# A change to a kernel

A Trainium2 kernel in raw Bass. Each change is traced through the code before it is run; then its result is given, and at the end why.

## The inputs

From the reference program:

~~~python
kernel_name = 'mk_cond_resid_d2_seqx_r4_6b2098'
_drawn_inputs = setup_inputs
def setup_inputs(seed: int=0):
    np.random.seed(seed)
    _w = jnp.asarray
    def _rec_inputs():
        import jax
        import jax.numpy as jnp
        _rk = jax.random.key(seed)
        x = -0.0003929 + 0.9999 * jax.random.normal(jax.random.fold_in(_rk, 1), (128, 64, 256), jnp.float32)
        _lenS = 64 - jax.random.randint(jax.random.fold_in(_rk, 7), (128,), 0, max(1, 64 // 4) + 1, jnp.int32)
        _lenS2 = 64 - jax.random.randint(jax.random.fold_in(_rk, 8), (128,), 0, max(1, 64 // 4) + 1, jnp.int32)
        itok_B_0_2 = jax.random.randint(jax.random.fold_in(_rk, 11), (128,), 0, 3, jnp.int32)
        condB_zX = jax.random.uniform(jax.random.fold_in(_rk, 12), (128,), jnp.float32, 0.0, 0.983423)
        condB_zY = jax.random.uniform(jax.random.fold_in(_rk, 13), (128,), jnp.float32, 0.0, 0.979075)
        condB_zR = jax.random.uniform(jax.random.fold_in(_rk, 14), (128,), jnp.float32, 0.0, 0.9968)
        return (x, itok_B_0_2, condB_zX, condB_zY, condB_zR)
    x, itok_B_0_2, condB_zX, condB_zY, condB_zR = _rec_inputs()
    def _L0_cond_setup():
        import jax, jax.numpy as jnp
        import numpy as np
        B, S, D, F, E = (8, 512, 256, 1024, 5)
        def _dense(x, wi_, wo_):
            return jax.nn.relu(x @ wi_) @ wo_
        key = jax.random.key(seed)
        ks = jax.random.split(key, 9)
        sc = 0.02
        return {'hidden_states': jax.random.normal(ks[0], (B, S, D), jnp.float32), 'type_label': jax.random.randint(ks[1], (B,), 0, E, jnp.int32), 'wi': jax.random.normal(ks[2], (E, D, F), jnp.float32) * sc, 'wo': jax.random.normal(ks[3], (E, F, D), jnp.float32) * sc, 'swi': jax.random.normal(ks[4], (2, D, F), jnp.float32) * sc, 'swo': jax.random.normal(ks[5], (2, F, D), jnp.float32) * sc, 'g1': jax.random.normal(ks[6], (3 * D, D), jnp.float32) * sc, 'g2': jax.random.normal(ks[7], (D, 3), jnp.float32) * sc}
    _L0_cond_all = _L0_cond_setup()
    _L0_cond_in = {k: v for k, v in _L0_cond_all.items() if k in ('wi', 'wo', 'swi', 'swo', 'g1', 'g2')}
    del _L0_cond_all
    def _L1_cond_setup():
        import jax, jax.numpy as jnp
        import numpy as np
        key = jax.random.key(seed)
        k1, k2, k3, k4 = jax.random.split(key, 4)
        B, H, W = (64, 256, 256)
        return {'y': jax.random.uniform(k1, (B, H, W), dtype=jnp.float32), 'zX': jax.random.uniform(k2, (B, 1), dtype=jnp.float32), 'zY': jax.random.uniform(k3, (B, 1), dtype=jnp.float32), 'zR': jax.random.uniform(k4, (B, 1), dtype=jnp.float32), 'dx': 1, 'dy': 1}
    _L1_cond_all = _L1_cond_setup()
    _L1_cond_in = {k: v for k, v in _L1_cond_all.items() if k in ()}
    del _L1_cond_all
    return {'x': x, 'itok_B_0_2': itok_B_0_2, 'condB_zX': condB_zX, 'condB_zY': condB_zY, 'condB_zR': condB_zR, 'L0_cond_wi': _L0_cond_in['wi'], 'L0_cond_wo': _L0_cond_in['wo'], 'L0_cond_swi': _L0_cond_in['swi'], 'L0_cond_swo': _L0_cond_in['swo'], 'L0_cond_g1': _L0_cond_in['g1'], 'L0_cond_g2': _L0_cond_in['g2']}
def setup_inputs(seed=0):
    import zlib
    import numpy as np
    out = dict(_drawn_inputs(seed))
    spreads = {}
    factors = {'L0_cond_g1': 8.0, 'L0_cond_g2': 8.0}
    for name, (base, spread) in spreads.items():
        noise = np.random.default_rng([zlib.crc32(name.encode()), seed]).standard_normal(out[name].shape)
        drawn = base * np.exp(spread * noise) if base else spread * noise
        out[name] = jnp.asarray(drawn.astype(out[name].dtype))
    for name, factor in factors.items():
        out[name] = (out[name] * factor).astype(out[name].dtype)
    return out
~~~

## The kernel

This version passes the check below. Parts that the changes do not touch are left out, as marked.

~~~python
from contextlib import ExitStack
import concourse.bass as bass
from concourse import mybir
F32 = mybir.dt.float32
F32R = mybir.dt.float32r
I32 = mybir.dt.int32
ALU = mybir.AluOpType
ACT = mybir.ActivationFunctionType
AX_X = mybir.AxisListType.X
NS, S, D, F, E = 128, 64, 256, 1024, 5
NC = F // 128
NBIG, NSMALL, NTINY = 13, 5, 4
NU = NBIG + NSMALL + NTINY
NSLOT = 8 * NBIG + 4 * NSMALL + 2 * NTINY
UNIT_ORDER = "BBTBBSBTBSBBTBSBSBTBSB"
UNIT_SIZE = {"B": 8, "S": 4, "T": 2}
SLOT_BASE = {"B": 0, "S": 8 * NBIG, "T": 8 * NBIG + 4 * NSMALL}
UNITS = [(SLOT_BASE[_k] + UNIT_SIZE[_k] * UNIT_ORDER[:_i].count(_k), UNIT_SIZE[_k]) for _i, _k in enumerate(UNIT_ORDER)]
NT = NS // 8
HRING = 3
NH = 4
LAG = 2
ROWS_AT = 4
WARM = 8
LAST_ORDER = (0, 3, 1, 2)
PRE, EXP, SH = "pre", "exp", "sh"
PASSES = ([(PRE, i) for i in range(2)] + [(EXP, u) for u in range(NU)] +
          [(SH, 2 * t + b) for t in range(NT) for b in range(2)])
FIRST = 2 + NU
NP = len(PASSES)
CHUNKS = [(n, c) for n in range(NP) for c in range(NC)]
G = len(CHUNKS)
def width(n):
    kind, i = PASSES[n]
    return 128 if kind == PRE else 512 if kind == SH else S * UNITS[i][1]
def blocks(n):
    return width(n) // 128
def tile_of(n):
    kind, i = PASSES[n]
    return 0 if kind == PRE else 1 + i if kind == EXP else 1 + NU + i // 2
def block_order(n):
    return LAST_ORDER if n == NP - 1 else range(blocks(n))
ACC = {}
for _n in range(NP):
    for _j in block_order(_n):
        ACC[_n, _j] = len(ACC) + 1
def acc_before(n, j):
    return max([ACC[m, j] for m in range(n) if (m, j) in ACC], default=0)
def tile_parts(n, c):
    if n == 1 and c in (4, 5):
        return [(1, c - 4)]
    return [(2, c // 6)] if n == 2 and c in (3, 6) else []
T_ORDER = ["counts"]
# ... lines 54 to 67 left out
T_AT = {key: i + 1 for i, key in enumerate(T_ORDER)}
XT_ORDER = [key for key in T_ORDER if isinstance(key, tuple)]
XT_AT = {key: i + 1 for i, key in enumerate(XT_ORDER)}
def next_tile(n, c):
    if c != (3 if n < FIRST - 1 else 4) or n < 3 or n >= NP - 2 or (n >= FIRST and PASSES[n][1] % 2 == 0):
        return None
    return tile_of(n) + 1
XZ_AT = {}
for _n, _c in CHUNKS:
    if next_tile(_n, _c) is not None:
        XZ_AT[next_tile(_n, _c)] = len(XZ_AT) + 1
LAST_PASS = {tile_of(n): n for n in range(NP)}
FIRST_CUTS = {(0, 4): [(0, 0)], (0, 5): [(0, 2)], (0, 6): [(0, 1)], (0, 7): [(0, 3)], (1, 3): [(2, 0)], (1, 6): [(2, 2)],
# ... lines 81 to 95 left out
def low_parts_at(n, c):
    if n < 2:
        return cuts_at(n, c)
    return cuts_at(n, c - 1) if c else cuts_at(n - 1, NC - 1) if n > 2 else []
CUT_ORDER = [k for n, c in CHUNKS for k in cuts_at(n, c)]
CUT_HI = {k: i + 1 for i, k in enumerate(CUT_ORDER)}
CUT_LO = CUT_HI
def slots_of(u):
    return UNITS[u]
class Tally:
    def __init__(self, sem):
        self.sem = sem
        self.n = 0
    def up(self, k=1):
        self.n += k
        return self.sem, k
def cond_resid_program(nc, x, itok, zx, zy, zr, wi, wo, swi, swo, g1, g2, out):
    eo_d = nc.dram_tensor("eo_scratch", (NS + NSLOT, S, D), F32, kind="Internal").ap()
    ctx = ExitStack()
    with ctx:
        def sb(name, shape, dt=F32, c=ctx):
            return c.enter_context(nc.sbuf_tensor(name, shape, dt))
        def sem(name):
            return ctx.enter_context(nc.semaphore(name))
        SWH = [sb(f"swh{i}", [128, 2, F], F32R) for i in range(2)]
        SWL = [sb(f"swl{i}", [128, 2, F], F32R) for i in range(2)]
        SWO = [sb(f"swo{i}", [128, NC, 2 * D], F32R) for i in range(2)]
        HH = sb("hh", [128, NH, 512], F32R)
        HL = sb("hl", [128, NH, 512], F32R)
        XH = [sb(f"xh{i}", [128, 1024], F32R) for i in range(2)]
        XL = [sb(f"xl{i}", [128, 1024], F32R) for i in range(2)]
        XF = sb("xf", [128, 2, 128])
        XS = [sb(f"xs{i}", [128, 4, D]) for i in range(2)]
        EO = [sb(f"eo{i}", [128, 4, D]) for i in range(2)]
        XZ = sb("xz", [128, 1024])
        HF = XZ[:, 0:512].rearrange("p (g n) -> p g n", g=NH)
# ... lines 132 to 134 left out
        ones = sb("ones", [128, 128])
        rowi = sb("rowi", [128, NSLOT])
        b8 = sb("b8", [128, 128])
        outdef = sb("outdef", [1, NSLOT])
        pid = sb("pid", [128, 3], I32)
        pidf = sb("pidf", [128, 3])
# ... lines 141 to 148 left out
        picked = sb("picked", [128, 7])
        msel = sb("msel", [128, NSLOT])
        rowf = sb("rowf", [1, 2, NSLOT])
        tab = sb("tab", [1, 3, NSLOT], I32)
        gT = sb("gT", [128, 6, 128])
        g2s = sb("g2s", [128, 2, 3])
        sm = sb("sm", [128, 12])
        vals = sb("vals", [128, 6])
        WB = sb("wb", [128, 6, NT])
        NZ = sb("nz", [128, NT])
        C2 = sb("c2", [128, NT])
        with ExitStack() as early:
            EWH = [sb(f"ewh{i}", [128, 2, F], F32R, early) for i in range(2)]
            EWL = [sb(f"ewl{i}", [128, 2, F], F32R, early) for i in range(2)]
            EWO = [sb(f"ewo{i}", [128, NC, 2 * D], F32R, early) for i in range(2)]
            RW = [sb(f"rw{i}", [128, 1024], F32, early) for i in range(4)]
        EI = [sb(f"ei{i}", [128, 4, D]) for i in range(2)]
        Y = [sb(f"y{i}", [128, 6, D]) for i in range(2)]
        SS = sb("ss", [128, 4, D])
        QQ = sb("qq", [128, 4, D])
        OT = [sb(f"ot{i}", [128, 4, D]) for i in range(2)]
# ... lines 170 to 175 left out
        hbank = [ctx.enter_context(nc.psum_tensor(f"hbank{i}", [128, 512], F32)) for i in range(HRING)]
        tbank = ctx.enter_context(nc.psum_tensor("tbank", [128, 512], F32))
        acc = [ctx.enter_context(nc.psum_tensor(f"acc{i}", [128, 512], F32)) for i in range(4)]
# ... lines 179 to 181 left out
        h_used = sem("h_used")
        acc_done = sem("acc_done")
        acc_hi = sem("acc_hi")
        acc_free = sem("acc_free")
        t_prod = sem("t_prod")
        t_hi = sem("t_hi")
        t_free = sem("t_free")
        x0_prod = sem("x0_prod")
        x0_done = sem("x0_done")
        w_in = [[sem(f"w_in{i}{p}") for p in range(4)] for i in range(2)]
        u_in = [sem(f"u_in{p}") for p in range(4)]
        w_hi = sem("w_hi")
        w_lo = sem("w_lo")
        xb_in = [sem(f"xb_in{i}") for i in range(2)]
        xz_done = sem("xz_done")
        xt_hi = sem("xt_hi")
        xt_lo = sem("xt_lo")
        x_in = [sem(f"x_in{i}") for i in range(2)]
        eo_out = [sem(f"eo_out{i}") for i in range(2)]
        last_out = sem("last_out")
        dve_seq = sem("dve_seq")
        quad = sem("quad")
        gate_exp = sem("gate_exp")
        consts = sem("consts")
        lapx = sem("lapx")
        itok_in = sem("itok_in")
        z_in = sem("z_in")
        g_in = sem("g_in")
        e0_in = sem("e0_in")
        ei_in = [sem(f"ei_in{i}") for i in range(2)]
        halo_in = [sem(f"halo_in{i}") for i in range(2)]
        o_out = [sem(f"o_out{i}") for i in range(2)]
        XB = RW[0:2]
        def unit_cols(a, k, w):
            return a[:, 0:2 * w].rearrange("p (g k n) -> p g k n", g=2, k=2)[:, :, k, :]
        def unit_rows(u, b, g):
            k = slots_of(u)[1]
            if k == 2:
                return slice(64 * g + 32 * b, 64 * g + 32 * b + 32), slice(0, 1)
            return slice(32 * (b % 4), 32 * (b % 4) + 32), slice(b // 4, 4, 2) if k == 8 else slice(0, 2)
        def tile_cols(a, k):
            return a[:].rearrange("p (j k n) -> p j k n", j=4, k=2)[:, :, k, :]
        def col(a):
            return a.rearrange("(p a) -> p a", a=1)
        def weights(n):
            kind, i = PASSES[n]
            if kind == EXP:
                return EWH[i % 2], EWL[i % 2], EWO[i % 2]
            return SWH[i % 2], SWL[i % 2], SWO[i % 2]
        def weight_set(n):
            kind, i = PASSES[n]
            return 2 + i if kind == EXP else i % 2
        def raw(ws, p):
            flat = (QQ, OT[0], EO[1], EO[0])[p][:].rearrange("q j d -> q (j d)") if ws == 1 else RW[p][:]
            return flat.rearrange("q (k f) -> q k f", k=2) if p < 2 else flat.rearrange("q (c d) -> q c d", c=4)
        def cut_parts(ws, p):
            wh, wl, woc = weights(ws)
            if p < 2:
                return wh[:, :, p * 512:(p + 1) * 512], wl[:, :, p * 512:(p + 1) * 512]
            cs = slice((p - 2) * 4, (p - 1) * 4)
            return woc[:, cs, 0:D], woc[:, cs, D:2 * D]
        def cut_done(ws, p):
            return w_lo, CUT_LO[ws, p]
        def piece_src(a, b, p):
            return a[:, :, p * 512:(p + 1) * 512] if p < 2 else b[:, (p - 2) * 4:(p - 1) * 4, :]
        def h_free(g):
            n, c = CHUNKS[g]
            if c == NC - 1:
                return acc_done, ACC[n, list(block_order(n))[-1]]
            return h_used, g + 1 - n
        def inner(t):
            return Y[t % 2][:, 1:5, :]
        def out_rows(a, t):
            return a[8 * t:8 * t + 8, :, :].rearrange("b (p j) d -> (b p) (j d)", j=4)
        x_slot = [0, 0]
        X_VAL = {}
        for tile in range(1 + NU + NT):
            x_slot[tile % 2] += 16 * (slots_of(tile - 1)[1] * (1 if tile <= 2 else 4) if 1 <= tile <= NU else 1)
            X_VAL[tile] = x_slot[tile % 2]
        def stores(u):
            return [(b, g) for b in range(slots_of(u)[1]) for g in ((0, 1) if slots_of(u)[1] == 2 else (None,))]
        def store_ends(u, b, g, v):
            ps, js = unit_rows(u, b, g or 0)
            to = eo_d[bass.ds(v, 1), :, :].rearrange("a (r g) d -> (a r) g d", g=2)
            return to if g is None else to[:, g:g + 1, :], EO[u % 2][ps, js, :]
        st_slot = [0, 0]
        ST_VAL = {}
        for u in range(NU):
            st_slot[u % 2] += 16 * len(stores(u)) // (2 if u == NU - 1 else 1)
            ST_VAL[u] = st_slot[u % 2]
        AT = {}
        block = ctx.enter_context(nc.Block())
        @block.vector
        def _(e):
            V = Tally(dve_seq)
            def T(i):
                return tmp[:, i:i + 1]
            e.memset(cols[:, 1:2], 1.0).then_inc(*V.up())
# ... lines 280 to 298 left out
            AT["oneh"] = V.n
            e.wait_ge(t_prod, T_AT["counts"])
            e.tensor_copy(ci[:, 4, :], tbank[:, 0:E]).then_inc(*V.up())
            e.wait_ge(dve_seq, V.n)
            e.tensor_scalar(ci[:, 5, :], tbank[:, E:2 * E], 1.0, None, ALU.add).then_inc(t_free, 1)
            e.wait_ge(x0_prod, 1)
            e.tensor_copy(XF[:].rearrange("p k n -> p (k n)"), acc[1][:, 0:256]).then_inc(x0_done, 1)
            e.wait_ge(t_free, T_AT["counts"])
            for a in range(3):
                e.tensor_scalar(ci[:, a, :], ci[:, 5, :], 3 - a, None, ALU.logical_shift_right).then_inc(*V.up())
# ... lines 309 to 316 left out
            def first_units():
# ... lines 318 to 328 left out
                e.tensor_scalar(T(4), T(3), 4.0, None, ALU.mult).then_inc(*V.up())
                e.tensor_scalar(alone, alone, -1.0, float(NSLOT // 2 - 1), ALU.mult, ALU.add).then_inc(*V.up())
                e.wait_ge(dve_seq, V.n)
                e.tensor_scalar(base, tbl[:, 12, :], T(4), None, ALU.add).then_inc(*V.up())
# ... lines 333 to 340 left out
            def own_pair():
                e.wait_ge(dve_seq, V.n)
                e.scalar_tensor_tensor(T(5), my_base, pair, my_alone, ALU.add, ALU.subtract).then_inc(*V.up())
                e.scalar_tensor_tensor(T(6), pair, my_big, my_shift, ALU.is_lt, ALU.mult).then_inc(*V.up())
                e.scalar_tensor_tensor(T(7), pair, -2.0, rank, ALU.mult, ALU.add).then_inc(*V.up())
                e.wait_ge(dve_seq, V.n)
                e.scalar_tensor_tensor(T(8), pair, my_small, T(5), ALU.is_lt, ALU.mult).then_inc(*V.up())
                e.wait_ge(dve_seq, V.n)
                e.scalar_tensor_tensor(T(9), T(8), T(6), my_alone, ALU.add, ALU.add).then_inc(*V.up())
            def own_slot():
                e.wait_ge(dve_seq, V.n)
                e.scalar_tensor_tensor(T(10), T(9), 2.0, T(7), ALU.mult, ALU.add).then_inc(*V.up())
                e.wait_ge(dve_seq, V.n)
                e.tensor_scalar(msel[:], rowi[:], T(10), None, ALU.is_equal).then_inc(*V.up())
                AT["msel"] = V.n
            def slot_table():
                e.wait_ge(t_prod, T_AT["rows"])
                e.tensor_copy(rowf[:].rearrange("p a n -> p (a n)"), tbank[0:1, 0:2 * NSLOT]).then_inc(*V.up())
                e.tensor_copy(tab[:, 2, :], tbank[0:1, 2 * NSLOT:3 * NSLOT]).then_inc(t_free, 1)
                e.wait_ge(dve_seq, V.n)
                e.tensor_copy(tab[:, 0, :], rowf[:, 0, :]).then_inc(*V.up())
                AT["samples"] = V.n
                e.wait_ge(consts, 7)
                e.scalar_tensor_tensor(rowf[:, 1, :], rowf[:, 1, :], 0.5, outdef[:],
                                       ALU.is_lt, ALU.mult).then_inc(*V.up())
                e.wait_ge(dve_seq, V.n)
                e.tensor_tensor(tab[:, 1, :], rowf[:, 0, :], rowf[:, 1, :], ALU.add).then_inc(*V.up())
                AT["targets"] = V.n
            def tile_low(tile, k):
                e.wait_ge(t_hi, XT_AT[tile, k])
                e.tensor_tensor(unit_cols(XL[tile % 2], k, 512), tbank[:].rearrange("p (g n) -> p g n", g=2),
                                unit_cols(XH[tile % 2], k, 512).bitcast(F32), ALU.subtract).then_inc(t_free, 1)
            def turn_tile(tile):
                if XZ_AT[tile] > 1:
                    e.wait_ge(xt_lo, XZ_AT[tile] - 1)
                if tile <= NU:
                    w = S * UNITS[tile - 1][1]
                    e.wait_ge(x_in[tile % 2], X_VAL[tile])
                    e.transpose(XZ[:, 0:2 * w], XS[tile % 2][:].rearrange("p j d -> p (j d)")[:, 0:2 * w]) \
                        .then_inc(xz_done, 1)
                    return
                t = tile - 1 - NU
                e.wait_ge(xb_in[t % 2], 256 * (t // 2 + 1))
                e.transpose(XZ[:], XB[t % 2][:]).then_inc(xz_done, 1)
            def tile_low_whole(tile):
                w = width(LAST_PASS[tile])
                e.wait_ge(xt_hi, XZ_AT[tile])
                e.tensor_tensor(XL[tile % 2][:, 0:2 * w], XZ[:, 0:2 * w], XH[tile % 2][:, 0:2 * w].bitcast(F32),
                                ALU.subtract).then_inc(xt_lo, 1)
            def gate_masks():
                e.tensor_scalar(mask16[:], rowi[:, 0:NT], pidf[:, 2:3], None, ALU.is_equal).then_inc(*V.up())
                e.tensor_scalar(selb[:], b8[:], pidf[:, 1:2], None, ALU.is_equal).then_inc(*V.up())
                e.wait_ge(z_in, 48)
                e.wait_ge(dve_seq, V.n)
                for a in range(3, 6):
                    e.tensor_scalar(wx[:, a, :], mask16[:], vals[:, a:a + 1], None, ALU.mult).then_inc(*V.up())
            def gate_softmax():
                e.wait_ge(t_prod, T_AT["logits"])
                e.tensor_copy(sm[:, 0:3], tbank[:, 0:3]).then_inc(t_free, 1)
                e.wait_ge(t_free, T_AT["logits"])
                e.tensor_reduce(sm[:, 3:4], sm[:, 0:3], AX_X, ALU.max).then_inc(*V.up())
                e.wait_ge(dve_seq, V.n)
# ... lines 403 to 414 left out
            def gate_spread():
                e.wait_ge(t_prod, T_AT["spread"])
                e.tensor_copy(WB[:].rearrange("p a t -> p (a t)"), tbank[:, 0:6 * NT]).then_inc(t_free, 1)
                e.wait_ge(t_free, T_AT["spread"])
                e.tensor_scalar(NZ[:], WB[:, 5, :], -1.0, None, ALU.mult).then_inc(*V.up())
                e.tensor_tensor(C2[:], WB[:, 3, :], WB[:, 4, :], ALU.add).then_inc(*V.up())
                e.wait_ge(dve_seq, V.n)
                e.tensor_scalar(C2[:], C2[:], -2.0, 1.0, ALU.mult, ALU.add).then_inc(*V.up())
                e.wait_ge(dve_seq, V.n)
                e.tensor_tensor(C2[:], C2[:], WB[:, 5, :], ALU.add).then_inc(*V.up())
                AT["wb"] = V.n
# ... lines 426 to 438 left out
            def evacuate(n):
                kind, i = PASSES[n]
                if kind == PRE:
                    e.wait_ge(acc_done, ACC[n, 0])
                    e.tensor_copy(S01[:, i, :], acc[0][:, 0:D]).then_inc(acc_free, 1)
                    return
                for j in block_order(n):
                    e.wait_ge(acc_hi, ACC[n, j] - 2)
                    if kind == EXP:
                        dst = EO[i % 2][:, j, :]
                        e.tensor_tensor(dst, acc[j][:, D:2 * D], dst, ALU.add).then_inc(acc_free, 1)
                    else:
                        t, b = i // 2, i % 2
                        dst = EO[b][:, j, :]
                        e.scalar_tensor_tensor(dst, acc[j][:, D:2 * D], WB[:, 1 + b, t:t + 1], dst,
                                               ALU.mult, ALU.add).then_inc(acc_free, 1)
                    if n == NP - 1:
                        y = inner(NT - 1)[:, j, :]
                        e.wait_ge(acc_free, ACC[n, j])
                        e.wait_ge(dve_seq, V.n)
                        e.tensor_tensor(y, y, EO[1][:, j, :], ALU.add).then_inc(*V.up())
                        AT["last", j] = V.n
            def cut_low(ws, p):
                hi, lo = cut_parts(ws, p)
                if (ws, p) == (3, 0):
                    e.wait_ge(*cut_done(1, 1))
                e.wait_ge(w_hi, CUT_HI[ws, p])
                e.tensor_tensor(lo, raw(ws, p), hi.bitcast(F32), ALU.subtract).then_inc(w_lo, 1)
            def residual(t):
                tile = 1 + NU + t
                e.wait_ge(ei_in[t % 2], 16 * (t // 2 + 1))
                e.wait_ge(x_in[tile % 2], X_VAL[tile])
                e.wait_ge(dve_seq, V.n)
                e.scalar_tensor_tensor(inner(t), EI[t % 2][:], WB[:, 0, t:t + 1], XS[tile % 2][:],
                                       ALU.mult, ALU.add).then_inc(*V.up())
                AT["residual", t] = V.n
            def add_shared(t, b):
                n = FIRST + 2 * t + b
                e.wait_ge(acc_free, ACC[n, 3])
                e.wait_ge(dve_seq, V.n)
                e.tensor_tensor(inner(t), inner(t), EO[b][:], ALU.add).then_inc(*V.up())
                AT["shared", t, b] = V.n
            def lap_x(t):
                y = inner(t)
                e.wait_ge(dve_seq, V.n)
                e.tensor_tensor(SS[:, :, 1:D - 1], y[:, :, 0:D - 2], y[:, :, 2:D], ALU.add).then_inc(*V.up())
                e.tensor_scalar(SS[:, :, 0:D:D - 1], y[:, :, 1:D:D - 3], 2.0, None, ALU.mult).then_inc(*V.up())
            def react(t):
                e.wait_ge(quad, t + 1)
                e.wait_ge(dve_seq, V.n)
                e.tensor_tensor(QQ[:], QQ[:], inner(t), ALU.mult).then_inc(*V.up())
            def add_x(t):
                e.wait_ge(dve_seq, V.n)
                e.scalar_tensor_tensor(QQ[:], SS[:], WB[:, 3, t:t + 1], QQ[:], ALU.mult,
                                       ALU.add).then_inc(*V.up())
            def lap_y(t):
                y = Y[t % 2]
                e.wait_ge(halo_in[t % 2], 96 * (t // 2 + 1))
                e.wait_ge(dve_seq, V.n)
                e.tensor_tensor(SS[:], y[:, 0:4, :], y[:, 2:6, :], ALU.add).then_inc(*V.up())
            def result(t):
                if t >= 2:
                    e.wait_ge(o_out[t % 2], 16 * (t // 2))
                e.wait_ge(dve_seq, V.n)
                e.scalar_tensor_tensor(OT[t % 2][:], SS[:], WB[:, 4, t:t + 1], QQ[:], ALU.mult,
                                       ALU.add).then_inc(*V.up())
                AT["result", t] = V.n
# ... lines 506 to 522 left out
            for g in range(G + LAG):
# ... lines 524 to 533 left out
                if (n, c) == (2, 2):
                    e.wait_ge(t_prod, T_AT["gate s"])
                    e.tensor_copy(gT[:, 2:6, :].rearrange("p a n -> p (a n)"), tbank[:]).then_inc(t_free, 1)
                if (n, c) == (FIRST, 3):
                    gate_masks()
                if (n, c) == (FIRST, 6):
                    e.wait_ge(t_prod, T_AT["gate e"])
                    e.tensor_copy(gT[:, 0:2, :].rearrange("p a n -> p (a n)"), tbank[:, 0:256]).then_inc(t_free, 1)
                if (n, c) == (FIRST, 7):
                    e.wait_ge(t_prod, T_AT["hidden"])
                    e.tensor_scalar(z1[:].rearrange("p a n -> p (a n)"), tbank[:, 0:256], 0.0, None,
                                    ALU.max).then_inc(t_free, 1)
# ... lines 546 to 583 left out
        def _(e):
# ... lines 585 to 589 left out
            e.matmul(tbank[:, 0:E], ltri[:], oneh[:], start=True, stop=True)
            e.matmul(tbank[:, E:2 * E], ones[:], oneh[:], start=True, stop=True).then_inc(t_prod, 1)
            e.wait_ge(consts, 5)
            e.wait_ge(x_in[0], X_VAL[0])
            e.transpose(acc[1][:, 0:128], XS[0][:, 0, 0:128], ident[:])
            e.transpose(acc[1][:, 128:256], XS[0][:, 0, 128:256], ident[:]).then_inc(x0_prod, 1)
            def slot_rows():
                e.wait_ge(t_free, T_AT["rows"] - 1)
                e.wait_ge(dve_seq, AT["msel"])
                for a in range(2):
                    e.matmul(tbank[0:1, a * NSLOT:(a + 1) * NSLOT], cols[:, a:a + 1], msel[:], start=True, stop=True)
                e.matmul(tbank[0:1, 2 * NSLOT:3 * NSLOT], cols[:, 2:3], msel[:], start=True,
                         stop=True).then_inc(t_prod, 1)
            def transposes(tile, k):
                src = XS[tile % 2]
                e.wait_ge(t_free, T_AT[tile, k] - 1)
                e.wait_ge(x_in[tile % 2], X_VAL[tile])
                for j in range(3):
                    e.transpose(tbank[:, j * 128:(j + 1) * 128], src[:, j, k * 128:(k + 1) * 128], ident[:])
                e.transpose(tbank[:, 384:512], src[:, 3, k * 128:(k + 1) * 128], ident[:]).then_inc(t_prod, 1)
            def gate_hidden():
                e.wait_ge(t_free, T_AT["hidden"] - 1)
                e.wait_ge(g_in, 32)
                for m in range(2):
                    for k in range(6):
                        i = e.matmul(tbank[:, m * 128:(m + 1) * 128], g1s[:, k, m * 128:(m + 1) * 128], gT[:, k, :],
                                     start=(k == 0), stop=(k == 5))
                i.then_inc(t_prod, 1)
            def first_product(g):
                n, c = CHUNKS[g]
# ... lines 620 to 634 left out
                if PASSES[n][0] == EXP:
                    xh, xl = ([unit_cols(a[tile % 2], k, w) for k in range(2)] for a in (XH, XL))
                    to = bank[:, 0:w].rearrange("p (g n) -> p g n", g=2)
                    if c == 0 and tile <= 2:
                        e.wait_ge(t_free, T_AT[tile, 1])
                    elif c == 0:
                        e.wait_ge(xt_lo, XZ_AT[tile])
                else:
                    xh, xl = ([tile_cols(a[tile % 2], k) for k in range(2)] for a in (XH, XL))
                    to = bank[:].rearrange("p (j n) -> p j n", j=4)
                    if c == 0:
                        e.wait_ge(xt_lo, XZ_AT[tile])
                if c % 4 == 0:
                    e.wait_ge(*cut_done(weight_set(n), c // 4))
# ... lines 649 to 654 left out
            def second_product(g):
# ... lines 656 to 658 left out
                if PASSES[n][0] == PRE:
                    if c == 0 and n > 0:
                        e.wait_ge(acc_free, acc_before(n, 0))
                    if c % 4 == 0:
                        e.wait_ge(w_in[n][2 + c // 4], 16)
# ... lines 664 to 670 left out
                for j in order:
                    js = slice(j * 128, (j + 1) * 128)
                    if c == 0 and acc_before(n, j):
                        e.wait_ge(acc_free, acc_before(n, j))
                    e.matmul(acc[j][:, 0:2 * D], HH[:, g % NH, js], woc[:, c, :], start=(c == 0), stop=False)
                    m = e.matmul(acc[j][:, D:2 * D], HL[:, g % NH, js], woc[:, c, 0:D], start=False, stop=last)
# ... lines 677 to 680 left out
            for g in range(G + LAG):
# ... lines 682 to 687 left out
                if (n, c) == (2, 2):
                    e.wait_ge(t_free, T_AT["gate s"] - 1)
                    e.wait_ge(acc_free, ACC[1, 0])
                    for a in range(2):
                        for k in range(2):
                            i = e.transpose(tbank[:, (2 * a + k) * 128:(2 * a + k + 1) * 128],
                                            S01[:, a, k * 128:(k + 1) * 128], ident[:])
                    i.then_inc(t_prod, 1)
                if (n, c) == (FIRST, 6):
                    e.wait_ge(t_free, T_AT["gate e"] - 1)
                    e.wait_ge(e0_in, 16)
                    e.transpose(tbank[:, 0:128], E0[:, 0:128], ident[:])
                    e.transpose(tbank[:, 128:256], E0[:, 128:256], ident[:]).then_inc(t_prod, 1)
                if (n, c) == (FIRST, 7):
                    gate_hidden()
                if (n, c) == (FIRST + 1, 0):
                    e.wait_ge(t_free, T_AT["logits"] - 1)
                    e.matmul(tbank[:, 0:3], z1[:, 0, :], g2s[:, 0, :], start=True, stop=False)
                    e.matmul(tbank[:, 0:3], z1[:, 1, :], g2s[:, 1, :], start=False, stop=True).then_inc(t_prod, 1)
                if (n, c) == (FIRST + 1, 1):
                    e.wait_ge(t_free, T_AT["spread"] - 1)
                    e.wait_ge(dve_seq, AT["gates"])
                    e.matmul(tbank[:, 0:6 * NT], selb[:], wx[:].rearrange("p a t -> p (a t)"), start=True,
                             stop=True).then_inc(t_prod, 1)
                if g < G:
                    first_product(g)
# ... lines 714 to 716 left out
        def _(e):
            regs = [e.alloc_register(f"first{k}") for k in range(4)]
            e.dma_start(itk[:], col(itok)).then_inc(itok_in, 16)
            def tile_high(tile, k):
                e.wait_ge(t_prod, T_AT[tile, k])
                e.activation(unit_cols(XH[tile % 2], k, 512), tbank[:].rearrange("p (g n) -> p g n", g=2),
                             ACT.Copy).then_inc(t_hi, 1)
            def tile_high_whole(tile):
                w = width(LAST_PASS[tile])
                e.wait_ge(xz_done, XZ_AT[tile])
                e.wait_ge(h_prod, (LAST_PASS[tile - 2] + 1) * NC)
                e.activation(XH[tile % 2][:, 0:2 * w], XZ[:, 0:2 * w], ACT.Copy).then_inc(xt_hi, 1)
            def hidden_high(g):
                n, c = CHUNKS[g]
                w = width(n)
                e.wait_ge(h_prod, g + 1)
                if g >= 2 * NC + NH:
                    e.wait_ge(*h_free(g - NH))
                e.activation(HH[:, g % NH, 0:w], hbank[g % HRING][:, 0:w], ACT.Relu).then_inc(h_hi, 1)
            def evacuate(n):
                kind, i = PASSES[n]
                for j in block_order(n):
                    if kind == EXP:
                        if j == 0 and i < 2:
                            e.wait_ge(*cut_done(1, 3 - i))
                        if j == 0 and i >= 2:
                            e.wait_ge(eo_out[i % 2], ST_VAL[i - 2])
                        e.wait_ge(acc_done, ACC[n, j])
                        e.activation(EO[i % 2][:, j, :], acc[j][:, 0:D], ACT.Copy).then_inc(acc_hi, 1)
                        continue
                    t, b = i // 2, i % 2
                    if j == 0 and t == 0:
                        e.wait_ge(eo_out[b], ST_VAL[NU - 1 if (NU - 1) % 2 == b else NU - 2])
                        e.wait_ge(last_out, 8 * slots_of(NU - 1)[1])
                        e.wait_ge(t_free, T_AT["spread"])
                    if j == 0 and t >= 1:
                        e.wait_ge(dve_seq, AT["shared", t - 1, b])
                    e.wait_ge(acc_done, ACC[n, j])
                    e.activation(EO[b][:, j, :], acc[j][:, 0:D], ACT.Copy,
                                 scale=WB[:, 1 + b, t:t + 1]).then_inc(acc_hi, 1)
            def cut_high(ws, p):
                if ws < 2:
                    e.wait_ge(w_in[ws][p], 16)
                else:
                    e.wait_ge(u_in[p], 16 * (ws - 1))
                    if ws >= 4:
                        e.wait_ge(acc_done, ACC[ws - 2, blocks(ws - 2) - 1])
                e.activation(cut_parts(ws, p)[0], raw(ws, p), ACT.Copy).then_inc(w_hi, 1)
            def first_samples():
                e.wait_ge(t_free, T_AT["rows"])
                e.wait_ge(dve_seq, AT["samples"])
                for b in range(1, 8, 2):
                    e.reg_load(regs[b // 2], tab[0:1, 0, b:b + 1])
                    v = e.snap(regs[b // 2], min_val=0, max_val=NS - 1)
                    ps, js = unit_rows(0, b, 0)
                    e.dma_start(XS[1][ps, js, :], x[bass.ds(v, 1), :, :].rearrange("a (r g) d -> (a r) g d", g=2)) \
                        .then_inc(x_in[1], 16)
            def quadratic(t):
                e.wait_ge(dve_seq, AT["shared", t, 1])
                if t == 0:
                    e.wait_ge(dve_seq, AT["wb"])
                if t >= 1:
                    e.wait_ge(dve_seq, AT["result", t - 1])
                e.activation(QQ[:], inner(t), ACT.Identity, scale=NZ[:, t:t + 1], bias=C2[:, t:t + 1]).then_inc(quad, 1)
# ... lines 781 to 808 left out
        def _(e):
            reg = e.alloc_register("expert")
            e.iota(pid[:, 0:1], [[1, 1]], base=0, channel_multiplier=1).then_inc(consts, 1)
            e.memset(ones[:], 1.0).then_inc(consts, 1)
            e.iota(rowi[:], [[1, NSLOT]], base=0, channel_multiplier=0,
                   allow_small_or_imprecise_dtypes=True).then_inc(consts, 1)
            e.wait_ge(consts, 3)
# ... lines 816 to 819 left out
            e.iota(b8[:], [[1, 8], [0, 16]], base=0, channel_multiplier=0,
                   allow_small_or_imprecise_dtypes=True).then_inc(consts, 1)
            e.iota(outdef[:], [[1, NSLOT]], base=NS, channel_multiplier=0,
                   allow_small_or_imprecise_dtypes=True).then_inc(consts, 1)
            def load_unit(u, pieces):
                ws = 2 + u
                e.reg_load(reg, tab[0:1, 2, slots_of(u)[0]:slots_of(u)[0] + 1])
                v = e.snap(reg, min_val=0, max_val=E - 1)
                a = wi[bass.ds(v, 1), :, :].rearrange("a (k p) f -> p (a k) f", p=128)
                b = wo[bass.ds(v, 1), :, :].rearrange("a (c p) d -> p (a c) d", p=128)
                for p in pieces:
                    e.wait_ge(*cut_done(0 if ws == 2 else ws - 1, p))
                    if ws == 2:
                        if p:
                            e.wait_ge(x_in[1], X_VAL[1])
                        g = 3 if p in (0, 2) else 7
                        if p < 2:
                            e.wait_ge(h_prod, g + 1)
                        else:
                            e.wait_ge(*h_free(g))
                    e.dma_start(raw(ws, p), piece_src(a, b, p)).then_inc(u_in[p], 16)
            e.wait_ge(t_free, T_AT["rows"])
            e.wait_ge(dve_seq, AT["samples"])
            load_unit(0, (0, 2, 1))
            load_unit(0, (3,))
            targets = [e.alloc_register(f"target{k}") for k in range(4)]
            def store_unit(u, part=1):
                s0, k = slots_of(u)
                e.wait_ge(acc_free, ACC[2 + u, blocks(2 + u) - 1])
                for i, (b, g) in enumerate(stores(u)[::part]):
                    e.reg_load(targets[i % 4], tab[0:1, 1, s0 + b:s0 + b + 1])
                    v = e.snap(targets[i % 4], min_val=0, max_val=NS + NSLOT - 1)
                    to, of = store_ends(u, b, g, v)
                    e.dma_start(to, of).then_inc(eo_out[u % 2], 16)
            e.wait_ge(dve_seq, AT["targets"])
            for u in range(1, NU):
                load_unit(u, (0, 2))
                if u >= 3:
                    store_unit(u - 3)
                load_unit(u, (1, 3))
            store_unit(NU - 3)
            store_unit(NU - 2)
            store_unit(NU - 1, 2)
            t = NT - 1
            for j in LAST_ORDER:
                y = inner(t)[:, j, :]
                e.wait_ge(dve_seq, AT["last", j])
                e.wait_ge(dve_seq, AT["result", t - 1])
                e.tensor_tensor(SS[:, j, 1:D - 1], y[:, 0:D - 2], y[:, 2:D], ALU.add).then_inc(lapx, 1)
                e.tensor_tensor(SS[:, j, 0:D:D - 1], y[:, 1:D:D - 3], y[:, 1:D:D - 3], ALU.add).then_inc(lapx, 1)
        @block.sync
        def _(e):
            regs = [e.alloc_register(f"sample{k}") for k in range(4)]
            def table_value(row, slot, k, hi):
                e.reg_load(regs[k], tab[0:1, row, slot:slot + 1])
                return e.snap(regs[k], min_val=0, max_val=hi)
            def load_unit_x(u, part=None):
                tile = 1 + u
                s0, k = slots_of(u)
                if tile == 2:
                    e.wait_ge(x0_prod, 1)
                    e.wait_ge(x_in[1], X_VAL[1])
                if tile in (3, 4):
                    e.wait_ge(t_prod, T_AT[tile - 2, 1])
                if tile >= 5:
                    e.wait_ge(xz_done, XZ_AT[tile - 2])
                to = XS[tile % 2][:].rearrange("p j d -> p (j d)")[:, 0:128 * k].rearrange("p (c b n) -> p c b n", c=4, b=k)
                for b in part or range(k):
                    v = table_value(0, s0 + b, b % 4, NS - 1)
                    sample = x[bass.ds(v, 1), :, :]
                    if tile <= 2:
                        ps, js = unit_rows(u, b, 0)
                        e.dma_start(XS[tile % 2][ps, js, :], sample.rearrange("a (r g) d -> (a r) g d", g=2)) \
                            .then_inc(x_in[tile % 2], 16)
                        continue
                    rows = sample.rearrange("a (r g) (k d) -> (a r) (g k) d", g=2, k=2)
                    for q in range(4):
                        qs = slice(32 * q, 32 * q + 32)
                        e.dma_start(to[qs, :, b, :], rows[:, :, qs]).then_inc(x_in[tile % 2], 16)
            def store_last():
                u = NU - 1
                s0, k = slots_of(u)
                e.wait_ge(acc_free, ACC[2 + u, blocks(2 + u) - 1])
                for i, (b, g) in enumerate(stores(u)[1::2]):
                    v = table_value(1, s0 + b, i % 4, NS + NSLOT - 1)
                    to, of = store_ends(u, b, g, v)
                    e.dma_start(to, of).then_inc(last_out, 16)
            def load_tile_x(t):
                tile = 1 + NU + t
                if t < 2:
                    e.wait_ge(xz_done, XZ_AT[tile - 2])
                else:
                    e.wait_ge(dve_seq, AT["residual", t - 2])
                e.dma_start(XS[tile % 2][:].rearrange("p j d -> p (j d)"), out_rows(x, t)).then_inc(x_in[tile % 2], 16)
            def load_tile_blocks(t):
                if t == 0:
                    e.wait_ge(*cut_done(1 + NU, 0))
                if t == 1:
                    e.wait_ge(*cut_done(1 + NU, 1))
                if t >= 2:
                    e.wait_ge(xz_done, XZ_AT[NU + t - 1])
                to = XB[t % 2][:].rearrange("p (j n) -> p j n", n=128)
                for q in range(4):
                    rows = x[8 * t + 2 * q:8 * t + 2 * q + 2, :, :].rearrange("b (m j) (k d) -> (b m) (j k) d", j=4, k=2)
                    for a in range(4):
                        e.dma_start(to[32 * a:32 * a + 32, :, 32 * q:32 * q + 32],
                                    rows[:, :, 32 * a:32 * a + 32]).then_inc(xb_in[t % 2], 16)
            def load_tile_eo(t):
                if t >= 2:
                    e.wait_ge(dve_seq, AT["residual", t - 2])
                e.dma_start(EI[t % 2][:].rearrange("p j d -> p (j d)"), out_rows(eo_d, t)).then_inc(ei_in[t % 2], 16)
            def shifted(t):
                y = Y[t % 2]
                for a, b in ((0, 112), (112, 127)):
                    e.dma_start(y[a + 1:b + 1, 0, :], y[a:b, 4, :]).then_inc(halo_in[t % 2], 16)
                    e.dma_start(y[a:b, 5, :], y[a + 1:b + 1, 1, :]).then_inc(halo_in[t % 2], 16)
            def halos(t):
                e.wait_ge(dve_seq, AT["shared", t, 1])
                shifted(t)
            def reflected(t):
                y = Y[t % 2]
                e.wait_ge(halo_in[t % 2], 96 * (t // 2) + 64)
                e.dma_start(y[0:128:16, 0, :], y[0:128:16, 2, :]).then_inc(halo_in[t % 2], 16)
                e.dma_start(y[15:128:16, 5, :], y[15:128:16, 3, :]).then_inc(halo_in[t % 2], 16)
            e.dma_start(XS[0][:, 0, :], x[:, 0, :]).then_inc(x_in[0], 16)
            for i in range(2):
                for p in (0, 2, 1, 3):
                    src = piece_src(swi[i].rearrange("(k p) f -> p k f", p=128),
                                    swo[i].rearrange("(c p) d -> p c d", p=128), p)
                    e.dma_start(raw(i, p), src).then_inc(w_in[i][p], 16)
            e.wait_ge(t_free, T_AT["rows"])
            e.wait_ge(dve_seq, AT["samples"])
            load_unit_x(0, range(0, 8, 2))
            load_unit_x(1)
            for a, z in enumerate((zx, zy, zr)):
                e.dma_start(vals[:, 3 + a:4 + a], col(z)).then_inc(z_in, 16)
            e.dma_start(g2s[:], g2.rearrange("(k p) d -> p k d", p=128)).then_inc(g_in, 16)
            e.wait_ge(dve_seq, AT["targets"])
            for u in range(NU):
                if u + 2 < NU:
                    load_unit_x(u + 2)
                elif u + 2 == NU:
                    load_tile_x(0)
                if u == NU - 1:
                    load_tile_blocks(0)
            store_last()
            e.wait_ge(eo_out[0], ST_VAL[NU - 1 if NU % 2 else NU - 2])
            e.wait_ge(eo_out[1], ST_VAL[NU - 2 if NU % 2 else NU - 1])
            e.wait_ge(last_out, 8 * slots_of(NU - 1)[1])
            e.dma_start(E0[:], eo_d[0:NS, 0, :]).then_inc(e0_in, 16)
            e.dma_start(g1s[:], g1.rearrange("(k p) d -> p k d", p=128)).then_inc(g_in, 16)
            load_tile_eo(0)
            load_tile_x(1)
            load_tile_blocks(1)
            load_tile_eo(1)
            for t in range(1, NT):
                halos(t - 1)
                reflected(t - 1)
                if t + 1 < NT:
                    load_tile_blocks(t + 1)
                    load_tile_x(t + 1)
                    load_tile_eo(t + 1)
                e.wait_ge(dve_seq, AT["result", t - 1])
                e.dma_start(out_rows(out, t - 1),
# ... lines 984 to 996 left out
_INS = ["x", "itok_B_0_2", "condB_zX", "condB_zY", "condB_zR", "L0_cond_wi", "L0_cond_wo", "L0_cond_swi",
        "L0_cond_swo", "L0_cond_g1", "L0_cond_g2"]
def kernel(**inputs):
# ... lines 1000 to 1004 left out
    for name in _INS:
        a = np.ascontiguousarray(inputs[name])
        arrays[f"in_{name}"] = a
        args.append(nc.dram_tensor(f"in_{name}", a.shape, mybir.dt.from_np(a.dtype), kind="ExternalInput").ap())
    args.append(nc.dram_tensor("out_0", (NS, S, D), F32, kind="ExternalOutput").ap())
# ... lines 1010 to 1013 left out
~~~

## The check

Each version is built for the chip and then run in the instruction-level simulator with its race detector on. The run must end, and the outputs must be finite and agree with the reference within bounds. A version can fail by a data race, a semaphore race, a deadlock, NaN or inf, wrong values, a read of memory that it has not written, or a refusal by the build. The simulator fills memory that was never written with NaN and refuses most reads of bytes that still belong to an earlier tile.

## Change 1, to the kernel above

~~~diff
--- before.py
+++ after.py
@@ -197,6 +197,7 @@
         xt_hi = sem("xt_hi")
         xt_lo = sem("xt_lo")
         x_in = [sem(f"x_in{i}") for i in range(2)]
+        xu_in = [sem(f"xu_in{i}") for i in range(2)]
         eo_out = [sem(f"eo_out{i}") for i in range(2)]
         last_out = sem("last_out")
         dve_seq = sem("dve_seq")
@@ -256,8 +257,13 @@
         x_slot = [0, 0]
         X_VAL = {}
         for tile in range(1 + NU + NT):
-            x_slot[tile % 2] += 16 * (slots_of(tile - 1)[1] * (1 if tile <= 2 else 4) if 1 <= tile <= NU else 1)
+            x_slot[tile % 2] += 16 * (slots_of(tile - 1)[1] if 1 <= tile <= 2 else 0 if 3 <= tile <= NU else 1)
             X_VAL[tile] = x_slot[tile % 2]
+        u_slot = [0, 0]
+        XU_VAL = {}
+        for tile in range(3, 1 + NU):
+            u_slot[tile % 2] += 16 * slots_of(tile - 1)[1]
+            XU_VAL[tile] = u_slot[tile % 2]
         def stores(u):
             return [(b, g) for b in range(slots_of(u)[1]) for g in ((0, 1) if slots_of(u)[1] == 2 else (None,))]
         def store_ends(u, b, g, v):
@@ -375,7 +381,7 @@
                     e.wait_ge(xt_lo, XZ_AT[tile] - 1)
                 if tile <= NU:
                     w = S * UNITS[tile - 1][1]
-                    e.wait_ge(x_in[tile % 2], X_VAL[tile])
+                    e.wait_ge(xu_in[tile % 2], XU_VAL[tile])
                     e.transpose(XZ[:, 0:2 * w], XS[tile % 2][:].rearrange("p j d -> p (j d)")[:, 0:2 * w]) \
                         .then_inc(xz_done, 1)
                     return
@@ -842,24 +848,34 @@
             e.wait_ge(dve_seq, AT["samples"])
             load_unit(0, (0, 2, 1))
             load_unit(0, (3,))
-            targets = [e.alloc_register(f"target{k}") for k in range(4)]
-            def store_unit(u, part=1):
+            regs = [e.alloc_register(f"row{k}") for k in range(4)]
+            def load_blocks(u):
+                tile = 1 + u
                 s0, k = slots_of(u)
-                e.wait_ge(acc_free, ACC[2 + u, blocks(2 + u) - 1])
-                for i, (b, g) in enumerate(stores(u)[::part]):
-                    e.reg_load(targets[i % 4], tab[0:1, 1, s0 + b:s0 + b + 1])
-                    v = e.snap(targets[i % 4], min_val=0, max_val=NS + NSLOT - 1)
-                    to, of = store_ends(u, b, g, v)
-                    e.dma_start(to, of).then_inc(eo_out[u % 2], 16)
+                if tile <= 4:
+                    e.wait_ge(t_prod, T_AT[tile - 2, 1])
+                else:
+                    e.wait_ge(xz_done, XZ_AT[tile - 2])
+                to = XS[tile % 2][:].rearrange("p j d -> p (j d)")[:, 0:128 * k] \
+                    .rearrange("p (c b n) -> p c b n", c=4, b=k)
+                for b in range(k):
+                    e.reg_load(regs[b % 4], tab[0:1, 0, s0 + b:s0 + b + 1])
+                    v = e.snap(regs[b % 4], min_val=0, max_val=NS - 1)
+                    rows = x[bass.ds(v, 1), :, :].rearrange("a r (k q n) -> q (a r k) n", k=2, q=4)
+                    e.dma_start(to[:, :, b, :], rows).then_inc(xu_in[tile % 2], 16)
+            for u in range(1, NU):
+                load_unit(u, (0, 2, 1, 3))
+                if u + 1 < NU:
+                    load_blocks(u + 1)
+            u = NU - 1
+            s0, k = slots_of(u)
             e.wait_ge(dve_seq, AT["targets"])
-            for u in range(1, NU):
-                load_unit(u, (0, 2))
-                if u >= 3:
-                    store_unit(u - 3)
-                load_unit(u, (1, 3))
-            store_unit(NU - 3)
-            store_unit(NU - 2)
-            store_unit(NU - 1, 2)
+            e.wait_ge(acc_free, ACC[2 + u, blocks(2 + u) - 1])
+            for i, (b, g) in enumerate(stores(u)[1::2]):
+                e.reg_load(regs[i % 4], tab[0:1, 1, s0 + b:s0 + b + 1])
+                v = e.snap(regs[i % 4], min_val=0, max_val=NS + NSLOT - 1)
+                to, of = store_ends(u, b, g, v)
+                e.dma_start(to, of).then_inc(last_out, 16)
             t = NT - 1
             for j in LAST_ORDER:
                 y = inner(t)[:, j, :]
@@ -879,31 +895,19 @@
                 if tile == 2:
                     e.wait_ge(x0_prod, 1)
                     e.wait_ge(x_in[1], X_VAL[1])
-                if tile in (3, 4):
-                    e.wait_ge(t_prod, T_AT[tile - 2, 1])
-                if tile >= 5:
-                    e.wait_ge(xz_done, XZ_AT[tile - 2])
-                to = XS[tile % 2][:].rearrange("p j d -> p (j d)")[:, 0:128 * k].rearrange("p (c b n) -> p c b n", c=4, b=k)
                 for b in part or range(k):
                     v = table_value(0, s0 + b, b % 4, NS - 1)
-                    sample = x[bass.ds(v, 1), :, :]
-                    if tile <= 2:
-                        ps, js = unit_rows(u, b, 0)
-                        e.dma_start(XS[tile % 2][ps, js, :], sample.rearrange("a (r g) d -> (a r) g d", g=2)) \
-                            .then_inc(x_in[tile % 2], 16)
-                        continue
-                    rows = sample.rearrange("a (r g) (k d) -> (a r) (g k) d", g=2, k=2)
-                    for q in range(4):
-                        qs = slice(32 * q, 32 * q + 32)
-                        e.dma_start(to[qs, :, b, :], rows[:, :, qs]).then_inc(x_in[tile % 2], 16)
-            def store_last():
-                u = NU - 1
+                    ps, js = unit_rows(u, b, 0)
+                    e.dma_start(XS[tile % 2][ps, js, :],
+                                x[bass.ds(v, 1), :, :].rearrange("a (r g) d -> (a r) g d", g=2)) \
+                        .then_inc(x_in[tile % 2], 16)
+            def store_unit(u, part=1):
                 s0, k = slots_of(u)
                 e.wait_ge(acc_free, ACC[2 + u, blocks(2 + u) - 1])
-                for i, (b, g) in enumerate(stores(u)[1::2]):
+                for i, (b, g) in enumerate(stores(u)[::part]):
                     v = table_value(1, s0 + b, i % 4, NS + NSLOT - 1)
                     to, of = store_ends(u, b, g, v)
-                    e.dma_start(to, of).then_inc(last_out, 16)
+                    e.dma_start(to, of).then_inc(eo_out[u % 2], 16)
             def load_tile_x(t):
                 tile = 1 + NU + t
                 if t < 2:
@@ -955,14 +959,13 @@
                 e.dma_start(vals[:, 3 + a:4 + a], col(z)).then_inc(z_in, 16)
             e.dma_start(g2s[:], g2.rearrange("(k p) d -> p k d", p=128)).then_inc(g_in, 16)
             e.wait_ge(dve_seq, AT["targets"])
-            for u in range(NU):
-                if u + 2 < NU:
-                    load_unit_x(u + 2)
-                elif u + 2 == NU:
+            for u in range(NU - 1):
+                if u == NU - 3:
                     load_tile_x(0)
-                if u == NU - 1:
+                if u == NU - 2:
                     load_tile_blocks(0)
-            store_last()
+                store_unit(u)
+            store_unit(NU - 1, 2)
             e.wait_ge(eo_out[0], ST_VAL[NU - 1 if NU % 2 else NU - 2])
             e.wait_ge(eo_out[1], ST_VAL[NU - 2 if NU % 2 else NU - 1])
             e.wait_ge(last_out, 8 * slots_of(NU - 1)[1])
~~~

### Trace

1. Hunks in order.
   - New semaphores `xu_in[0..1]`.
   - `X_VAL` now counts tiles 0 to 2 and tiles above `NU`; `XU_VAL` counts tiles 3 to 22 at 16 per slot.
   - `turn_tile` waits `xu_in` for unit tiles.
   - Pool queue: the `store_unit` calls go; `load_blocks` fills `XS` for units 2 to 21 with one DMA per sample; Pool takes over the odd half of the last unit's stores (`last_out`).
   - Sync queue: `load_unit_x` keeps only tiles 1 and 2; `store_unit` arrives (`eo_out`); `store_last` goes.
   - Sync main loop: stores 0 to 20, with `load_tile_x(0)` at u=19 and `load_tile_blocks(0)` at u=20.

2. Constants. NU = 22, FIRST = 24, and unit u is pass n = u+2 with tile u+1. The order string begins B B T and ends B, so units 0, 1 and 21 have 8 slots.

3. Semaphore counts.
   - `X_VAL`: tile 0 gives 16 in slot 0. Tile 1 gives 128 in slot 1, and tile 2 gives 144 in slot 0. Tiles 3 to 22 add 0. Tile 23 gives 144 in slot 1, and tile 24 gives 160 in slot 0.
   - Actual increments: `x_in[1]` gets eight DMAs for tile 1 (four from sync, four from `first_samples`), then one for tile 23, which is 144.
   - `XU_VAL`: tile 3 (unit 2, T) gives 32 in slot 1, matching two DMAs. Tile 4 (unit 3, B) gives 128 in slot 0. Tile 5 (unit 4, B) gives 160 in slot 1. Each agrees with `for b in range(k)` at 16 per DMA.

4. Is the data layout of the single DMA the same? The old form put `x[v, 2r+g, 128k+32q+n]` at partition 32q+r, block c = 2g+k, column n. The new source `"a r (k q n) -> q (a r k) n"` has shape [4, 128, 32]. The merge is legal: row step 256 is twice k step 128, giving one step of 128, count 128. Source position (q, m, n) reads row m//2, half m%2. The destination `to[:, :, b, :]` is [128, 4, 32]. Taken in element order, 4p+c = 128q+m with p = 32q+r gives m = 4r+c, so the row is 2r+c//2 and the half is c%2. That is the old mapping, for partition 0 as for partition 127 (q=3, r=31, c=3: m=127, row 63, half 1).

5. Is the operand pair legal? Both sides hold 16384 elements, but they split them as [4,128,32] and [128,4,32]. Every printed older DMA uses equal shapes, so no line here shows the unequal form accepted. The Trainium skill (DMA: Bandwidth & Descriptors) takes each access pattern's slowest dimension separately and picks an engine count dividing both, and it reports DRAM copies with differently split sides. That supports differing splits at the hardware level, while a builder check on shapes remains unknown. The destination steps partitions only in dim 0, so that page's later-dimension partition warning does not apply. Innermost runs are 32 floats on both sides, about 512 descriptors a DMA. This stays an open risk, not a finding.

6. Overwriting `XS`. Tile 3 goes into `XS[1]` after `t_prod` reaches `T_AT[1, 1]`, and PE waited `x_in[1]` before those transposes, so tile 1's loads and reads are both over. Tile 4 uses `T_AT[2, 1]` the same way. Tile 5 waits `xz_done` at `XZ_AT[3]` = 1, and the DVE transpose behind it waited for all 32 of `xu_in[1]`. Two loads therefore never share one `xu_in` value in flight. At the other end, tile 22 waits tile 20's transpose. `load_tile_x(0)` waits `XZ_AT[21]` before reusing `XS[1]`, and `load_tile_x(1)` waits `XZ_AT[22]`.

7. Pool order as a deadlock question. `load_blocks(u+1)` now sits behind all four pieces of `load_unit(u)`, each waiting for a cut of weight set u+1.
   - First trip, u=1: cuts of set 2 are set in passes 0 and 1 by the printed part of `FIRST_CUTS`, then tile 3 loads; it is turned at pass 3, chunk 3.
   - Middle trip, u=10: needs set 11's cuts. `cut_high` makes them wait for `acc_done` of pass 9, so they run around pass 10. Tile 12 follows, with `xz_done` of tile 10 coming from pass 10, chunk 3. Tile 12 is needed at pass 12, chunk 3.
   - Last trip with blocks, u=20: set 21's cuts, then tile 22, turned at pass 22.

   The exact cut chunks lie in `cuts_at`, partly left out. Cuts around pass u need only tiles already requested by earlier trips. No cycle shows.

8. Sync order as a deadlock question. `evacuate` of unit i waits `eo_out[i%2]` for unit i-2. Store 18 is issued before `load_tile_x(0)`, so unit 20 can drain. `load_tile_x(0)` waits for tile 21's turn in pass 21, which depends on Pool and not on store 19. `load_tile_blocks(0)` waits `cut_done(23, 0)`, made around pass 22. Unit 21 needs store 19, issued before it. Store 20 comes after it, and only later shared work needs that. `turn_tile(23)` at pass 23, chunk 4 finds `xb_in[0]` at 256 reachable, since 16 DMAs are issued before store 20.

9. Store contents and counts. Sync reads `tab` row 1 after `dve_seq` reaches `AT["targets"]`, printed before its loop. Pool reads row 0 after `AT["samples"]`, and row 1 only after its own new `targets` wait. `store_unit` waits `acc_free` for the last block before reading `EO`. The last unit splits 4 and 4: `[::2]` on sync adds 64 to `eo_out[1]`, matching the halved `ST_VAL`, and `[1::2]` on Pool adds 64 to `last_out`, matching 8*8. Store u+2 follows an ACT write of the same buffer that waited for store u, so `eo_out` has no mixed increments.

10. Waits removed with `store_last`. `EI` and `Y` reuse the early weight space, and `load_tile_eo(0)` reads rows of `eo_d` that unit 21's stores may write, so sync needs pass 23 finished before it. `store_unit(NU - 1, 2)` supplies the same `acc_free` wait on sync. E0's read of `eo_d` remains behind both `eo_out` waits and `last_out`. Pool's final `SS` writes remain behind `AT["last", j]`.

11. Neighbours and names. Pool's DMAs of weights and blocks target different buffers (`RW` and `XS`). The Pool register count is unchanged, one plus four, and `snap` follows each load. `xu_in` adds two semaphores; the full number in use cannot be formed, since some declarations are left out.

12. Weighing. No race, miscount or cycle follows from the printed lines. The riskiest new access is Pool's write of `XS[tile % 2]`, closed by `xz_done` at `XZ_AT[tile - 2]` and by `T_AT[tile - 2, 1]` for tiles 3 and 4. The remaining doubt is the builder's view of the unequal DMA shapes, which would show as a refusal. The forecast is a pass.

Verdict before the run: it passes the check (chance of passing: 71 in 100).

### Result

The version passed the check.

## Why change 1 passed

A near version deadlocked:

~~~text
DeadlockException: Deadlock detected!
simulate(): machine quiescent with 45 timeline(s) still parked — deadlock:
  core 0 I-13629: parked on SemWait { wait: SyncWait { sync_type: semaphore, id: 128, ant_name: Some("xz_done"), wait_mode: sem_ge_imm, wait_value: Some(1), wait_reg: None }, receive_overhead_ns: 0 }
  core 0 I-15061: parked on SemWait { wait: SyncWait { sync_type: semaphore, id: 125, ant_name: Some("w_lo"), wait_mode: sem_ge_imm, wait_value: Some(17), wait_reg: None }, receive_overhead_ns: 8 }
[cut]
~~~

From that version to this one (the hunks that bear on the fault; 2 others are left out):

~~~diff
--- before.py
+++ after.py
@@ -257,6 +258,11 @@
         X_VAL = {}
         for tile in range(1 + NU + NT):
-            x_slot[tile % 2] += 16 * (slots_of(tile - 1)[1] * (1 if tile <= 2 else 4) if 1 <= tile <= NU else 1)
+            x_slot[tile % 2] += 16 * (slots_of(tile - 1)[1] if 1 <= tile <= 2 else 0 if 3 <= tile <= NU else 1)
             X_VAL[tile] = x_slot[tile % 2]
+        u_slot = [0, 0]
+        XU_VAL = {}
+        for tile in range(3, 1 + NU):
+            u_slot[tile % 2] += 16 * slots_of(tile - 1)[1]
+            XU_VAL[tile] = u_slot[tile % 2]
         def stores(u):
             return [(b, g) for b in range(slots_of(u)[1]) for g in ((0, 1) if slots_of(u)[1] == 2 else (None,))]
@@ -376,5 +382,5 @@
                 if tile <= NU:
                     w = S * UNITS[tile - 1][1]
-                    e.wait_ge(x_in[tile % 2], X_VAL[tile])
+                    e.wait_ge(xu_in[tile % 2], XU_VAL[tile])
                     e.transpose(XZ[:, 0:2 * w], XS[tile % 2][:].rearrange("p j d -> p (j d)")[:, 0:2 * w]) \
                         .then_inc(xz_done, 1)
@@ -843,22 +849,32 @@
             load_unit(0, (0, 2, 1))
             load_unit(0, (3,))
-            targets = [e.alloc_register(f"target{k}") for k in range(4)]
-            def store_unit(u, part=1):
+            regs = [e.alloc_register(f"row{k}") for k in range(4)]
+            def load_blocks(u):
+                tile = 1 + u
                 s0, k = slots_of(u)
-                e.wait_ge(acc_free, ACC[2 + u, blocks(2 + u) - 1])
-                for i, (b, g) in enumerate(stores(u)[::part]):
-                    e.reg_load(targets[i % 4], tab[0:1, 1, s0 + b:s0 + b + 1])
-                    v = e.snap(targets[i % 4], min_val=0, max_val=NS + NSLOT - 1)
-                    to, of = store_ends(u, b, g, v)
-                    e.dma_start(to, of).then_inc(eo_out[u % 2], 16)
+                if tile <= 4:
+                    e.wait_ge(t_prod, T_AT[tile - 2, 1])
+                else:
+                    e.wait_ge(xz_done, XZ_AT[tile - 2])
+                to = XS[tile % 2][:].rearrange("p j d -> p (j d)")[:, 0:128 * k] \
+                    .rearrange("p (c b n) -> p c b n", c=4, b=k)
+                for b in range(k):
+                    e.reg_load(regs[b % 4], tab[0:1, 0, s0 + b:s0 + b + 1])
+                    v = e.snap(regs[b % 4], min_val=0, max_val=NS - 1)
+                    rows = x[bass.ds(v, 1), :, :].rearrange("a r (k q n) -> q (a r k) n", k=2, q=4)
+                    e.dma_start(to[:, :, b, :], rows).then_inc(xu_in[tile % 2], 16)
+            for u in range(1, NU):
+                load_unit(u, (0, 2, 1, 3))
+                if u + 1 < NU:
+                    load_blocks(u + 1)
+            u = NU - 1
+            s0, k = slots_of(u)
             e.wait_ge(dve_seq, AT["targets"])
-            for u in range(1, NU):
-                load_unit(u, (0, 2))
-                if u >= 3:
-                    store_unit(u - 3)
-                load_unit(u, (1, 3))
-            store_unit(NU - 3)
-            store_unit(NU - 2)
-            store_unit(NU - 1, 2)
+            e.wait_ge(acc_free, ACC[2 + u, blocks(2 + u) - 1])
+            for i, (b, g) in enumerate(stores(u)[1::2]):
+                e.reg_load(regs[i % 4], tab[0:1, 1, s0 + b:s0 + b + 1])
+                v = e.snap(regs[i % 4], min_val=0, max_val=NS + NSLOT - 1)
+                to, of = store_ends(u, b, g, v)
+                e.dma_start(to, of).then_inc(last_out, 16)
             t = NT - 1
             for j in LAST_ORDER:
@@ -880,27 +896,17 @@
                     e.wait_ge(x0_prod, 1)
                     e.wait_ge(x_in[1], X_VAL[1])
-                if tile in (3, 4):
-                    e.wait_ge(t_prod, T_AT[tile - 2, 1])
-                if tile >= 5:
-                    e.wait_ge(xz_done, XZ_AT[tile - 2])
-                to = XS[tile % 2][:].rearrange("p j d -> p (j d)")[:, 0:128 * k].rearrange("p (c b n) -> p c b n", c=4, b=k)
                 for b in part or range(k):
                     v = table_value(0, s0 + b, b % 4, NS - 1)
-                    sample = x[bass.ds(v, 1), :, :]
-                    if tile <= 2:
-                        ps, js = unit_rows(u, b, 0)
-                        e.dma_start(XS[tile % 2][ps, js, :], sample.rearrange("a (r g) d -> (a r) g d", g=2)) \
-                            .then_inc(x_in[tile % 2], 16)
-                        continue
-                    rows = sample.rearrange("a (r g) (k q n) -> q (a r g k) n", g=2, k=2, q=4)
-                    e.dma_start(to[:, :, b, :], rows).then_inc(x_in[tile % 2], 16)
-            def store_last():
-                u = NU - 1
+                    ps, js = unit_rows(u, b, 0)
+                    e.dma_start(XS[tile % 2][ps, js, :],
+                                x[bass.ds(v, 1), :, :].rearrange("a (r g) d -> (a r) g d", g=2)) \
+                        .then_inc(x_in[tile % 2], 16)
+            def store_unit(u, part=1):
                 s0, k = slots_of(u)
                 e.wait_ge(acc_free, ACC[2 + u, blocks(2 + u) - 1])
-                for i, (b, g) in enumerate(stores(u)[1::2]):
+                for i, (b, g) in enumerate(stores(u)[::part]):
                     v = table_value(1, s0 + b, i % 4, NS + NSLOT - 1)
                     to, of = store_ends(u, b, g, v)
-                    e.dma_start(to, of).then_inc(last_out, 16)
+                    e.dma_start(to, of).then_inc(eo_out[u % 2], 16)
             def load_tile_x(t):
                 tile = 1 + NU + t
~~~

The place most easily broken is the pairing of the loads of tiles 3 to 22 with the wait in `turn_tile`. The rule comes from the code: a wait must ask for what the DMAs really add. Here `e.dma_start(to[:, :, b, :], rows).then_inc(xu_in[tile % 2], 16)` runs once per slot, and `u_slot[tile % 2] += 16 * slots_of(tile - 1)[1]` counts once per slot. Tile 3 has two slots: 32 added, 32 awaited.

The near version already used one DMA per sample, but `x_slot` kept the factor 4 for tiles after 2. Tile 3 awaited `x_in[1]` at 128 + 128 = 256. Tile 1 gave 128 and tile 3 gave 32, so it stopped at 160; the next load into that slot, tile 5, first waits `xz_done` at 1. DVE never made the transpose that raises `xz_done`. `XZ_AT[3]` is 1, so two waits ask for `xz_done` at 1: that sync wait before tile 5 and the one in `tile_high_whole(3)` on the ACT queue. The message does not name the queue of its park on `xz_done`, but both waits need the transpose of tile 3. The park on `w_lo` at 17 is likely downstream of the stopped DVE queue.

Slot reuse is held by `xz_done` at `XZ_AT[tile - 2]`, and by `T_AT[tile - 2, 1]` for tiles 3 and 4.

On a chip. No chip run of this version is shown, and a pass in the simulator leaves that open.

The trace in hindsight. The forecast was right. Step 3 decided it: it counted 32, 128 and 160 on `xu_in` against one DMA per slot, exactly what the near version had wrong. Step 7 is false where it says "cuts of set 2 are set in passes 0 and 1 by the printed part": the printed entries for set 2 are only `(2, 0)` and `(2, 2)`, both in pass 1, and `load_unit(1, (0, 2, 1, 3))` needs all four. Step 5 draws support from the skill page's DRAM copies with differently split sides, but that page lists them among runs over the descriptor limit that timed out, so they do not show such a pair completing. Step 9 calls Pool's wait for `AT["targets"]` new; the diff keeps that line and only moves the code around it. The rest of step 7's cut timing rested on left-out `cuts_at` lines; the pass settles that no cycle arises in the simulator. It also settles step 5's doubt: the builder accepts [4, 128, 32] against [128, 4, 32].

To carry over. When several DMAs per item become one, recount every semaphore total that the waits take from a formula, and compare the first waited value with the increments actually issued.
